# A change to a kernel

A Trainium2 kernel in raw Bass for eight cores. Each change is traced through the code before it is run; then its result is given, and at the end why.

## The inputs

From the reference program:

~~~python
kernel_name = 'mk_sandwich_d1_jaxref_2048_308333'
def setup_inputs(seed: int = 0):
    np.random.seed(seed)
    _w = jnp.asarray
    def _L0_attn_setup():
        import jax, jax.numpy as jnp
        import numpy as np
        B, S, DM = (2, 2048, 2048)
        H, KVH, HD = (16, 4, 128)
        REP = H // KVH
        ROPE_BASE = 10000.0
        EPS = 1e-06
        def _rope_tables(seq_len, dim):
            inv_freq = 1.0 / ROPE_BASE ** (jnp.arange(0, dim, 2, dtype=jnp.float32) / dim)
            t = jnp.arange(seq_len, dtype=jnp.float32)
            freqs = jnp.outer(t, inv_freq)
            emb = jnp.concatenate([freqs, freqs], -1)
            return (jnp.cos(emb), jnp.sin(emb))
        def _rotate_half(x):
            d = x.shape[-1] // 2
            return jnp.concatenate([-x[..., d:], x[..., :d]], axis=-1)
        key = jax.random.key(seed)
        k0, k1, k2, k3, k4 = jax.random.split(key, 5)
        w = lambda k, o, i: jax.random.normal(k, (o, i), jnp.float32) * (1.0 / np.sqrt(i))
        return {'x': jax.random.normal(k0, (B, S, DM), jnp.float32), 'Wq': w(k1, H * HD, DM), 'Wk': w(k2, KVH * HD, DM), 'Wv': w(k3, KVH * HD, DM), 'Wo': w(k4, DM, H * HD)}
    _L0_attn_in = _L0_attn_setup()
    def _L0_ffn_setup():
        import jax, jax.numpy as jnp
        import numpy as np
        EPS = 1e-08
        def _quantize(w):
            gamma = jnp.mean(jnp.abs(w))
            return jnp.clip(jnp.round(w / (gamma + EPS)), -1.0, 1.0)
        def _bitlinear(x, w):
            return jnp.matmul(x, _quantize(w).T)
        key = jax.random.key(seed)
        k1, k2, k3, k4 = jax.random.split(key, 4)
        d, h = (2048, 5632)
        x = jax.random.normal(k1, (4, 2048, d), dtype=jnp.float32)
        w1 = jax.random.normal(k2, (h, d), dtype=jnp.float32)
        w2 = jax.random.normal(k3, (h, d), dtype=jnp.float32)
        w3 = jax.random.normal(k4, (d, h), dtype=jnp.float32)
        return {'x': x, 'w1': w1, 'w2': w2, 'w3': w3}
    _L0_ffn_in = _L0_ffn_setup()
    _d = {
        "L0_attn_x": _L0_attn_in["x"],
        "L0_attn_Wq": _L0_attn_in["Wq"],
        "L0_attn_Wk": _L0_attn_in["Wk"],
        "L0_attn_Wv": _L0_attn_in["Wv"],
        "L0_attn_Wo": _L0_attn_in["Wo"],
        "L0_ffn_w1": _L0_ffn_in["w1"],
        "L0_ffn_w2": _L0_ffn_in["w2"],
        "L0_ffn_w3": _L0_ffn_in["w3"],
    }
    _x0 = _d["L0_attn_x"]
    _d["L0_attn_x"] = jax.random.normal(jax.random.fold_in(jax.random.key(seed), 1), (8, 2048, 2048), dtype=_x0.dtype)
    del _x0
    return _d
~~~

## The kernel

This version passes the check below. Parts that the changes do not touch are left out, as marked.

~~~python
import numpy as np
import ml_dtypes
from contextlib import ExitStack
import concourse.bass as bass
import concourse.mybir as mybir
from concourse.bass_utils import run_bass_kernel_spmd
from concourse.alu_op_type import AluOpType as OP
F32 = mybir.dt.float32
BF16 = mybir.dt.bfloat16
FP8 = mybir.dt.float8e4
AF = mybir.ActivationFunctionType
AXL = mybir.AxisListType
BF = ml_dtypes.bfloat16
S, D, HD = 2048, 2048, 128
NT = 16
HFF = 5632
NHC = HFF // 128
NW = HFF * D
# ... lines 19 to 24 stand in the diff
KF = 131072
VT = 147456
RING = 163840
WB = 180224
CS = 188416
TMP = 196608
FIX = 208896
W3Q = 65536
HIDO = 155648
QS = 188416
SB = 200704
SIG = 204800
HID0 = 163840
HID1 = 0
X1D = 24576
OD = 40960
class Pieces:
    def __init__(self):
        self.rows = []
        self.at = {}
# ... lines 45 to 51 stand in the diff
            self.at.setdefault(place, []).append(n)
            tot[eng] += 1
            self.cnt.append(dict(tot))
            if kind != "gam":
                self.cast[(kind, idx)] = tot[eng]
        def gamma(place, engs):
            for e in engs:
                k = next(gam, None)
                if k is not None:
                    put(place, e, "gam", k)
        for c in range(8):
            put(("x", 0), "A", "wv", c)
# ... lines 64 to 70 stand in the diff
            if 13 <= r < 17:
                strip = r - 13
            elif 29 <= r < 33:
                strip = 4 + r - 29
            elif 45 <= r < 49:
                strip = 8 + r - 45
            elif 56 <= r < 60:
                strip = 12 + r - 56
            if strip is not None:
                put(("u", r), "A", "wq", 2 * strip)
                put(("u", r), "A", "wq", 2 * strip + 1)
                gamma(("u", r), "D")
            elif r >= 68:
# ... lines 84 to 97 stand in the diff
PC = Pieces()
NPC = len(PC.rows)
NRA, NRD = PC.cnt[-1]["A"], PC.cnt[-1]["D"]
def q_unit(r):
    if r < 16:
        return r % 4, r // 4
# ... lines 104 to 122 stand in the diff
            sl = n % 2 if n < 4 else (n - 2) % 3
            seen[sl] += 1
            self.slot.append(sl)
            self.use.append(seen[sl])
            self.prev.append(last[sl])
            last[sl] = n
# ... lines 129 to 135 stand in the diff
def build_nc():
    nc = bass.Bass("TRN2", target_bir_lowering=False)
    def ext(name, shape, dt=F32):
        return nc.dram_tensor(name, shape, dt, kind="ExternalInput").ap()
    x0 = ext("x0", [S, D])
    wqk = ext("wqk", [20, 2, 128, 1024])
    wv = ext("wv", [8, 128, 1024])
    wo = ext("wo", [16, 2, 128, 1024])
    w1s = ext("w1s", [NHC, 128, 2048])
    w2s = ext("w2s", [NHC, 128, 2048])
    w3s = ext("w3s", [NHC, 128, 2048])
    cosd = ext("cosd", [128, S], BF16)
    sind = ext("sind", [128, S], BF16)
    cst = ext("cst", [128, 512], BF16)
    y = nc.dram_tensor("y", [S, D], F32, kind="ExternalOutput").ap()
    x1s = nc.dram_tensor("x1s", [S, D], F32, kind="Internal").ap()
    hids = nc.dram_tensor("hids", [8, 128, NHC, 256], BF16, kind="Internal").ap()
    with ExitStack() as ctx:
        big = ctx.enter_context(nc.sbuf_tensor("arena", [128, ARENA_F32], F32))
        psa = ctx.enter_context(nc.psum_tensor("psa", [128, 2048], F32))
        psb = ctx.enter_context(nc.psum_tensor("psb", [128, 2048], F32))
        arena = big[:]
        def sem(name):
            return ctx.enter_context(nc.semaphore(name))
        def f32(off, cols):
            return arena[:, off // 4:off // 4 + cols]
# ... lines 162 to 165 left out
        def bank(k, c0=0, n=512):
            t = psa if k < 4 else psb
            return t[:, 512 * (k % 4) + c0:512 * (k % 4) + c0 + n]
        def bank16(k):
            return bank(k).bitcast(BF16)
        def after(eng, s, n):
            if n > 0:
                eng.wait_ge(s, n)
# ... lines 174 to 192 left out
        gcol = f32(FIX + 1024, 220)
        onesf = f32(FIX + 1904, 128)
        stats = [f32(FIX + 2416 + 96 * n, 24) for n in range(2)]
        col = f32(FIX + 2608, 64)
        mv = [col[:, 2 * n:2 * n + 2] for n in range(2)]
        lnv = [col[:, 4 + n:5 + n] for n in range(2)]
        rstd = [col[:, 6 + n:7 + n] for n in range(2)]
        mv2, lnv2, rstd2 = col[:, 8:10], col[:, 10:11], col[:, 11:12]
        nmr = col[:, 12:13]
        eps_ln, eps_ln4, eps_at = col[:, 13:14], col[:, 14:15], col[:, 15:16]
        gsum = col[:, 16:19]
        thr = col[:, 20:26]
        wo_t = b16(XN, 16 * 2048).rearrange("p (c o) -> p c o", o=2048)
        ob = [f32(KF + 8192 * n, 2048) for n in range(2)]
        xr = [f32(VT + 8192 * n, 2048) for n in range(2)]
        cring = [f32(RING + 8192 * n, 2048) for n in range(3)]
# ... lines 209 to 214 stand in the diff
                b16(HID1, NHC * 256).rearrange("p (h t) -> p h t", t=256)]
        x1d = [f32(X1D + 8192 * n, 2048) for n in range(2)]
        od = [f32(OD + 8192 * n, 2048) for n in range(2)]
        def strip(g, h):
            if g == 3:
                return b16([WB, WB + 4096, KF, KF + 4096][h], 2048)
            return b16(49152 + 4096 * h, 2048)
        def unit_strip(r):
            return strip(None if r < 16 else (r - 16) // 16, r % 4)
        def qchunk(g, i):
            return q_all[:, 4 * g:4 * g + 4, 128 * i:128 * i + 128]
        def hv(ap):
            return ap.rearrange("p (h t) -> p h t", t=128)
        x_ld = [sem(f"x_ld{n}") for n in range(4)]
        c_ld = sem("cst_ld")
        cs_ld = sem("cossin_ld")
        r_ld = [sem(f"ring_ld{n}") for n in range(4)]
        r_act, r_dve = sem("ring_act"), sem("ring_dve")
        setup = sem("setup")
        a_bn, a_stat, a_ln, a_rstd = sem("a_bn"), sem("a_stat"), sem("a_ln"), sem("a_rstd")
        a_xn, a_tr, a_xnt = sem("a_xn"), sem("a_tr"), sem("a_xnt")
        a_pv, a_v = sem("a_pv"), sem("a_v")
        a_p, a_qb, a_cs, a_rot = sem("a_p"), sem("a_qb"), sem("a_cs"), sem("a_rot")
        a_exp, a_min, a_fin = sem("a_exp"), sem("a_min"), sem("a_fin")
        t_s, t_m, t_nd, t_ln, t_x = sem("t_s"), sem("t_m"), sem("t_nd"), sem("t_ln"), sem("t_x")
        t_o, t_sc, t_st = sem("t_o"), sem("t_sc"), sem("t_st")
        t_kt, t_ke = sem("t_kt"), sem("t_ke")
        xr_ld = [sem(f"xr_ld{n}") for n in range(2)]
        x1_st = [sem(f"x1_st{n}") for n in range(2)]
        b_u, b_cp, b_bn, b_st1, b_ln1 = sem("b_u"), sem("b_cp"), sem("b_bn"), sem("b_st1"), sem("b_ln1")
        b_r1, b_nm, b_xb, b_x1 = sem("b_r1"), sem("b_nm"), sem("b_xb"), sem("b_x1")
        b_bn2, b_st2, b_ln2, b_r2 = sem("b_bn2"), sem("b_st2"), sem("b_ln2"), sem("b_r2")
# ... lines 247 to 253 stand in the diff
        h_first = sem("hid_first")
        x1_ld = [sem(f"x1_ld{n}") for n in range(2)]
# ... lines 256 to 261 stand in the diff
        ND = [sum(parts(t) for t in range(k)) for k in range(NT + 1)]
        block = ctx.enter_context(nc.Block())
        @block.sync
        def _(sp):
            def load_piece(n):
                _, kind, k = PC.rows[n]
                if kind == "wv":
                    src = wv[k]
                elif kind == "wk":
                    src = wqk[k // 2, k % 2]
                elif kind == "wq":
                    src = wqk[4 + k // 2, k % 2]
                elif kind == "wo":
                    src = wo[k // 2, k % 2]
                else:
                    w = w1s if k < 88 else w2s
                    src = w[(k % 88) // 2, :, 1024 * (k % 2):1024 * (k % 2) + 1024]
                if n >= 4:
                    if PC.rows[n - 4][0] == "A":
                        sp.wait_ge(r_act, PC.cnt[n - 4]["A"])
                    else:
                        sp.wait_ge(r_dve, PC.cnt[n - 4]["D"])
                sp.dma_start(out=ring[n % 4], in_=src).then_inc(r_ld[n % 4], 16)
            def load_pieces(place):
                for n in PC.at.get(place, []):
                    load_piece(n)
            sp.dma_start(out=cst_t, in_=cst).then_inc(c_ld, 16)
            load_pieces(("x", 0))
            for i in range(1, NT):
                if i == 8:
                    sp.dma_start(out=cos_t, in_=cosd).then_inc(cs_ld, 16)
                if i == 9:
                    sp.dma_start(out=sin_t, in_=sind).then_inc(cs_ld, 16)
                load_pieces(("x", i))
            for r in range(NU):
                load_pieces(("u", r))
            for n in range(4):
                load_pieces(("t", n))
# ... lines 300 to 306 stand in the diff
                if p is None:
                    if SC.slot[n] < 2:
                        sp.wait_ge(r_act, NRA)
# ... lines 310 to 315 stand in the diff
                    sp.wait_ge(c_sgn, SC.signs[SC.rows[p]])
                sl = SC.slot[n]
                sp.dma_start(out=cring[sl], in_=src).then_inc(s_ld[sl], 16)
            for i in range(NT):
                load_pieces(("b", i))
            for n in range(len(SC.rows)):
                load_strip(n)
            def load_x1(t):
                if t < 2:
                    sp.wait_ge(c_u, len(UNITS))
                    sp.wait_ge(x1_st[t], 128)
                else:
                    sp.wait_ge(d_y, ND[t - 1])
                sp.dma_start(out=x1d[t % 2], in_=x1s[128 * t:128 * t + 128, :]).then_inc(x1_ld[t % 2], 16)
            sp.wait_ge(h_st[0], 16 * 20)
            sp.wait_ge(h_st[1], 16 * 20)
            sp.wait_ge(c_sgn, 2 * NHC + NHC)
            sp.dma_start(out=hbuf[0][:, 0:40], in_=hids[0, :, 0:40]).then_inc(h_first, 16)
            sp.wait_ge(h_st[0], 16 * 22)
            sp.wait_ge(h_st[1], 16 * 22)
            sp.dma_start(out=hbuf[0][:, 40:44], in_=hids[0, :, 40:44]).then_inc(h_ld[0], 16)
            load_x1(0)
            sp.dma_start(out=hbuf[1], in_=hids[1]).then_inc(h_ld[1], 16)
            load_x1(1)
            for t in range(2, NT):
                if t % 2 == 0 and t + 2 < NT:
                    sp.wait_ge(d_u, 4 * t)
                    sp.dma_start(out=hbuf[(t // 2 + 1) % 2], in_=hids[t // 2 + 1]).then_inc(
                        h_ld[(t // 2 + 1) % 2], 16)
                load_x1(t)
            sp.wait_ge(y_st[0], 16 * 8)
            sp.wait_ge(y_st[1], 16 * (7 + 4))
        @block.gpsimd
        def _(pool):
            for i in range(NT):
                after(pool, a_xn, i - 3)
# ... lines 352 to 355 left out
            for i in range(NT):
                pool.wait_ge(b_x1, i + 1)
                pool.dma_start(out=x1s[128 * i:128 * i + 128, :], in_=ob[i % 2]).then_inc(x1_st[i % 2], 16)
# ... lines 359 to 361 left out
            for hc in range(NHC):
                pool.wait_ge(c_hid, 4 * hc + 4)
                pool.dma_start(out=hids[:, :, hc, :].rearrange("a p t -> p a t"),
                               in_=hout[hc % 2].rearrange("p (a t) -> p a t", t=256)).then_inc(h_st[hc % 2], 16)
            for t in range(NT):
                n = D // parts(t)
# ... lines 368 to 372 left out
        def _(pe):
            def transposes(src, banks, s, first_wait):
                for half in range(2):
                    first_wait(half)
                    for k in range(8):
                        d = 8 * half + k
                        mm = pe.transpose(bank16(banks[half])[:, 128 * k:128 * k + 128],
                                          src[:, 128 * d:128 * d + 128], ident)
                    mm.then_inc(s, 1)
            def t1(i):
# ... lines 383 to 385 left out
                def banks_free(half):
                    after(pe, a_xnt, 2 * (i - 2) + half + 1)
                transposes(xnb[i % 2], (4, 5) if i % 2 == 0 else (6, 7), a_tr, banks_free)
            def v_unit(i):
                pe.wait_ge(a_xnt, 2 * i + 2)
                if i == 0:
                    pe.wait_ge(r_act, PC.cast[("wv", 7)])
                after(pe, a_v, i - 1)
                for d in range(16):
                    mm = pe.matmul(bank(i % 2), xn_all[:, i // 4, d, 128 * (i % 4):128 * (i % 4) + 128],
                                   wvb[:, 512 * d:512 * d + 512], start=(d == 0), stop=(d == 15))
                mm.then_inc(a_pv, 1)
# ... lines 398 to 402 left out
            def unit_mms(r, d0, d1):
                w = unit_strip(r)
                tb = q_unit(r)[1]
                for d in range(d0, d1):
                    mm = pe.matmul(bank(r % 2), w[:, 128 * d:128 * d + 128], xn_all[:, tb, d],
                                   start=(d == 0), stop=(d == 15))
                return mm
            def rot(r):
                pe.wait_ge(a_cs, r + 1)
                after(pe, a_fin, r)
                pe.matmul(bank(2), ident, qc, start=True, stop=False)
                pe.matmul(bank(2), perm, qs, start=False, stop=True).then_inc(a_rot, 1)
            def scores(j):
                g, i = j // 16, j % 16
                pe.wait_ge(a_fin, 16 + 16 * g + 4 * (i // 4) + 4)
                after(pe, t_m, j)
                pe.matmul(bank(3), kf_all[:, g, 128 * i:128 * i + 128], qchunk(g, i),
                          start=True, stop=True).then_inc(t_s, 1)
            def state(j):
# ... lines 422 to 428 left out
                pe.matmul(bank(6, 0, 128), kt, v_all[:, i, 128 * g:128 * g + 128],
                          start=(i == 0), stop=False, skip_group_check=True)
                pe.matmul(bank(6, 128, 128), kt, ones,
                          start=False, stop=False, skip_group_check=True).then_inc(t_sc, 1)
            def num_den(j):
                g, i = j // 16, j % 16
                pe.wait_ge(t_m, j + 1)
                after(pe, t_o, j)
                if i > 0:
                    pe.wait_ge(t_st, upd_count(j - 1))
                pe.matmul(bank(4), v_all[:, i, 128 * g:128 * g + 128], sm[j % 2],
                          start=True, stop=(i == 0))
                if i > 0:
                    pe.matmul(bank(4), st[(j - 1) % 2][:, 0:128], qchunk(g, i), start=False, stop=True)
                after(pe, t_x, j)
                mm = pe.matmul(bank(5), ones, sm[j % 2], start=True, stop=(i == 0))
                if i > 0:
                    mm = pe.matmul(bank(5), st[(j - 1) % 2][:, 128:256], qchunk(g, i),
                                   start=False, stop=True)
                mm.then_inc(t_nd, 1)
            def k_tokens(b):
                after(pe, t_ke, b)
                pe.wait_ge(a_fin, 16)
                for k in range(4):
                    i = 4 * (b % 4) + k
                    mm = pe.transpose(bank16(7)[:, 128 * k:128 * k + 128],
                                      kf_all[:, b // 4, 128 * i:128 * i + 128], ident)
                mm.then_inc(t_kt, 1)
            for r in range(NU):
                sidx, tb = q_unit(r)
                if r < 16:
                    pe.wait_ge(r_act, PC.cast[("wk", 2 * sidx + 1)])
                    pe.wait_ge(a_xnt, 8 * tb + 8)
                elif tb == 0:
                    pe.wait_ge(r_act, PC.cast[("wq", 2 * (sidx - 4) + 1)])
# ... lines 464 to 483 left out
            def wo_mm(i, oc, b, u):
                return pe.matmul(bank(BR[u % 6]), q_all[:, oc, 128 * i:128 * i + 128],
# ... lines 486 to 488 left out
            for n in range(7):
# ... lines 490 to 502 left out
                for oc in range(oc_next, oc_next + (4 if n == 6 else 2)):
                    pe.wait_ge(r_act, PC.cast[("wo", 2 * oc + 1)])
                    for b in ([0, 1, 3] if n == 0 else range(4)):
                        mm = wo_mm(0, oc, b, b)
                        if oc == 15:
                            mm.then_inc(b_u, 1)
                oc_next += 2
            def t2(i, banks):
                pe.wait_ge(b_xn, i + 1)
                def banks_free(half):
                    after(pe, b_xnt, 2 * (i - 1) + half + 1)
                transposes(xn2[i % 2], banks, b_tr, banks_free)
            xn2 = xnb
            for i in range(1, NT):
                if i == 1:
                    pe.wait_ge(t_o, 64)
                    pe.wait_ge(t_m, 64)
                for b in range(4):
                    u = 4 * i + b
                    after(pe, b_cp, u - 5)
                    for oc in range(16):
                        mm = wo_mm(i, oc, b, u)
                    mm.then_inc(b_u, 1)
                if i == 1:
                    pe.wait_ge(t_x, 64)
                    pe.wait_ge(t_st, 60)
# ... lines 529 to 565 stand in the diff
                return pe.matmul(bank(4 * (t % 2) + b), hbuf[(t // 2) % 2][:, hc, 128 * (t % 2):128 * (t % 2) + 128],
                                 w3q[:, hc, 512 * b:512 * b + 512], start=(hc == 0), stop=(hc == NHC - 1))
            for t in range(NT):
                if t == 0:
                    pe.wait_ge(c_sig, 4 * NHC)
                    pe.wait_ge(c_q, 3 * NHC)
                    pe.wait_ge(h_first, 16)
                    for hc in range(NHC):
                        if hc == 40:
                            pe.wait_ge(h_ld[0], 16)
                        for b in range(4):
                            mm = ffn2_mm(0, b, hc)
                            if hc == NHC - 1:
                                mm.then_inc(d_u, 1)
# ... lines 580 to 583 left out
                if t == 1:
                    pe.wait_ge(c_hid, 4 * NHC)
                for b in range(4):
                    after(pe, d_cp, 4 * (t - 2) + b + 1)
                    for hc in range(NHC):
                        mm = ffn2_mm(t, b, hc)
                    mm.then_inc(d_u, 1)
        @block.scalar
        def _(act):
            def use_pieces(place):
                for n in PC.of(place, "A"):
                    _, kind, k = PC.rows[n]
                    act.wait_ge(r_ld[n % 4], 16 * (n // 4 + 1))
                    src = ring[n % 4]
                    if kind == "gam":
                        act.activation(src, src, AF.Abs, accum_out=gcol[:, k:k + 1]).then_inc(r_act, 1)
                        continue
                    if kind == "wv":
                        dst = wvb[:, 1024 * k:1024 * k + 1024]
                    elif kind == "wk":
                        dst = strip(None, k // 2)[:, 1024 * (k % 2):1024 * (k % 2) + 1024]
                    elif kind == "wq":
# ... lines 606 to 608 left out
                        elif h < 2:
# ... lines 610 to 616 left out
                    act.copy(dst, src).then_inc(r_act, 1)
# ... lines 618 to 627 left out
            def copy_v(i):
                act.wait_ge(a_pv, i + 1)
                act.copy(v_all[:, i], bank(i % 2)).then_inc(a_v, 1)
# ... lines 631 to 642 left out
            def copy_qb(r):
                act.wait_ge(a_p, r + 1)
                after(act, a_cs, r - 1)
                act.copy(qb[r % 2], bank(r % 2)).then_inc(a_qb, 1)
            def exp_r(r):
                act.wait_ge(a_rot, r + 1)
                after(act, a_fin, r)
                act.activation(ex, bank(2), AF.Exp).then_inc(a_exp, 1)
            def recip(j):
                act.wait_ge(t_nd, j + 1)
                after(act, t_o, j)
                act.activation(rc, bank(5), AF.Ln, bias=eps_at).then_inc(t_ln, 1)
# ... lines 655 to 664 left out
            def copy_o(i, b):
                u = 4 * i + b
                act.wait_ge(b_u, u + 1)
                if b == 0:
                    if i < 2:
                        act.wait_ge(t_s, 64)
                    else:
                        act.wait_ge(x1_st[i % 2], 16 * (i // 2))
                        act.wait_ge(b_xn, i - 1)
                act.copy(ob[i % 2][:, 512 * b:512 * b + 512], bank(BR[u % 6])).then_inc(b_cp, 1)
# ... lines 675 to 683 left out
            def rstd_x1(i):
                act.wait_ge(b_st2, i + 1)
                act.activation(lnv2, mv2[:, 1:2], AF.Ln, bias=eps_ln4, scale=4.0).then_inc(b_ln2, 1)
                act.wait_ge(b_ln2, i + 1)
                act.activation(rstd2, lnv2, AF.Exp, scale=-0.5).then_inc(b_r2, 1)
            def evict2(i):
                for half in range(2):
                    act.wait_ge(b_tr, 2 * i + half + 1)
                    act.copy(q_all[:, 8 * half:8 * half + 8, 128 * i:128 * i + 128],
                             hv(bank16(((5, 6) if i < 15 else (3, 7))[half]))).then_inc(b_xnt, 1)
            def signs(row):
                kind, k = row
                n = SC.n[row]
                c = SC.signs[row]
# ... lines 698 to 713 stand in the diff
                after(act, c_q, c - 1)
                act.activation(sb, src, AF.Sign, bias=thr[:, 2 * w + 1:2 * w + 2]).then_inc(c_sgn, 1)
            for b in range(4):
                copy_o(0, b)
            use_pieces(("b", 0))
            for i in range(1, NT + 1):
                rstd_o(i - 1)
                if i >= 2:
                    evict2(i - 2)
                x_bias(i - 1)
                if i < NT:
                    copy_o(i, 0)
                    copy_o(i, 1)
                rstd_x1(i - 1)
                if i < NT:
                    copy_o(i, 2)
                    copy_o(i, 3)
                    use_pieces(("b", i))
                if i >= 14:
                    signs(("q", i - 14))
# ... lines 734 to 754 stand in the diff
                if b == 0:
                    after(act, y_st[t % 2], 16 * (t // 2))
                    if t < 2:
                        act.wait_ge(c_u, len(UNITS))
                act.copy(od[t % 2][:, 512 * b:512 * b + 512], bank(4 * (t % 2) + b)).then_inc(d_cp, 1)
            def rstd_d(t):
                act.wait_ge(d_st, t + 1)
                act.activation(lnv[0], mv[0][:, 1:2], AF.Ln, bias=eps_ln4).then_inc(d_ln, 1)
                act.wait_ge(d_ln, t + 1)
                act.activation(rstd[0], lnv[0], AF.Exp, scale=-0.5).then_inc(d_r, 1)
            def bias_d(t):
                act.wait_ge(d_nm, t + 1)
                act.wait_ge(x1_ld[t % 2], 16 * (t // 2 + 1))
                n = D // parts(t)
                for c in range(0, D, n):
# ... lines 770 to 781 left out
        def _(dve):
# ... lines 783 to 785 left out
            dve.memset(gcol, 0.0)
            dve.memset(onesf, 1.0).then_inc(setup, 1)
            def use_pieces(place):
                for n in PC.of(place, "D"):
                    k = PC.rows[n][2]
                    dve.wait_ge(r_ld[n % 4], 16 * (n // 4 + 1))
                    dve.reduce_sum(gcol[:, k:k + 1], ring[n % 4], axis=AXL.X,
                                   apply_absolute_value=True).then_inc(r_dve, 1)
            def bn(src, st_, b, s):
                return dve.bn_stats(st_[:, 6 * b:6 * b + 6], src[:, 512 * b:512 * b + 512]).then_inc(s, 1)
# ... lines 796 to 801 left out
            def norm1(i):
                dve.wait_ge(a_rstd, i + 1)
                after(dve, a_tr, 2 * (i - 1))
                dve.tensor_scalar(xnb[i % 2], xb[i % 4], mv[i % 2][:, 0:1], rstd[i % 2],
                                  OP.subtract, OP.mult).then_inc(a_xn, 1)
# ... lines 807 to 812 left out
            def cos_sin(r):
                tb = q_unit(r)[1]
# ... lines 815 to 817 left out
                after(dve, a_rot, r)
                dve.tensor_tensor(qc, qb[r % 2], cos_t[:, 512 * tb:512 * tb + 512], OP.mult)
                dve.tensor_tensor(qs, qb[r % 2], sin_t[:, 512 * tb:512 * tb + 512], OP.mult).then_inc(a_cs, 1)
            def clip(r):
                dve.wait_ge(a_exp, r + 1)
                dve.tensor_scalar(ex, ex, 1.0, None, OP.min).then_inc(a_min, 1)
            def elu1(r):
                sidx, tb = q_unit(r)
                dst = (kf_all[:, sidx] if sidx < 4 else q_all[:, sidx - 4])[:, 512 * tb:512 * tb + 512]
                dve.wait_ge(a_min, r + 1)
                dve.scalar_tensor_tensor(dst, bank(2), 1.0, ex, OP.add, OP.max).then_inc(a_fin, 1)
            def masked(j):
                dve.wait_ge(t_s, j + 1)
                after(dve, t_nd, j - 1)
                dve.tensor_tensor(hv(sm[j % 2]), hv(bank(3)),
                                  mask[:, None, :].to_broadcast([128, 4, 128]), OP.mult).then_inc(t_m, 1)
            def state_copy(j):
# ... lines 835 to 837 left out
                after(dve, t_nd, j)
                dve.tensor_copy(st[j % 2], bank(6, 0, 256)).then_inc(t_st, 1)
            def attn_out(j):
                dve.wait_ge(t_x, j + 1)
                dve.tensor_tensor(qchunk(j // 16, j % 16), hv(bank(4)), hv(rc), OP.mult).then_inc(t_o, 1)
            def k_tokens(b):
                dve.wait_ge(t_kt, b + 1)
                after(dve, t_sc, upd_count(4 * b - 5) if b >= 2 else 0)
# ... lines 846 to 864 left out
            def stat_o(i, b):
                dve.wait_ge(b_cp, 4 * i + b + 1)
                bn(ob[i % 2], stats[0], b, b_bn)
            def aggr_o(i):
                dve.wait_ge(b_bn, 4 * i + 4)
                dve.bn_aggr(mv[0], stats[0]).then_inc(b_st1, 1)
            def neg_mean(i):
                dve.wait_ge(b_r1, i + 1)
                dve.tensor_scalar(nmr, mv[0][:, 0:1], rstd[0], -1.0, OP.mult, OP.mult).then_inc(b_nm, 1)
            def x1_tile(i):
                dve.wait_ge(b_xb, i + 1)
                dve.scalar_tensor_tensor(ob[i % 2], ob[i % 2], rstd[0], xr[i % 2],
                                         OP.mult, OP.add).then_inc(b_x1, 1)
                dve.wait_ge(b_x1, i + 1)
                for b in range(4):
# ... lines 880 to 885 stand in the diff
                    dve.wait_ge(b_tr, 2 * (i - 1))
                else:
                    dve.wait_ge(a_p, NU)
                dve.tensor_scalar(xnb[i % 2], ob[i % 2], mv2[:, 0:1], rstd2,
                                  OP.subtract, OP.mult).then_inc(b_xn, 1)
            for b in range(3):
                stat_o(0, b)
            use_pieces(("b", 0))
            for i in range(1, NT + 1):
                stat_o(i - 1, 3)
                aggr_o(i - 1)
                neg_mean(i - 1)
                x1_tile(i - 1)
                if i < NT:
                    stat_o(i, 0)
                    stat_o(i, 1)
                norm2(i - 1)
                if i < NT:
# ... lines 904 to 921 stand in the diff
                    dve.tensor_tensor(qst[s % 3], qst[s % 3], sb, OP.add).then_inc(c_q, 1)
            def add_signs(row):
                dve.wait_ge(c_sgn, SC.signs[row])
                dst = qst[row[1] % 3] if row[0] == "q" else w3q[:, row[1]]
# ... lines 926 to 962 stand in the diff
                bn(od[t % 2], stats[0], b, d_bn)
            def finish(t):
                dve.wait_ge(d_bn, 4 * t + 4)
                dve.bn_aggr(mv[0], stats[0]).then_inc(d_st, 1)
                dve.wait_ge(d_r, t + 1)
                dve.tensor_scalar(nmr, mv[0][:, 0:1], rstd[0], -1.0, OP.mult, OP.mult).then_inc(d_nm, 1)
                n = D // parts(t)
                for k in range(parts(t)):
                    dve.wait_ge(d_xb, ND[t] + k + 1)
                    dve.scalar_tensor_tensor(od[t % 2][:, n * k:n * k + n], od[t % 2][:, n * k:n * k + n],
                                             rstd[0], x1d[t % 2][:, n * k:n * k + n],
                                             OP.mult, OP.add).then_inc(d_y, 1)
            for t in range(NT):
                for b in range(4):
# ... lines 977 to 979 left out
def _host_pack(Wq, Wk, Wv, Wo, w1, w2, w3):
# ... lines 981 to 987 left out
    w1p = np.ascontiguousarray(
        f(w1).reshape(NHC, 128, 16, 128).transpose(0, 3, 2, 1)).reshape(NHC, 128, 2048)
    w2p = np.ascontiguousarray(
        f(w2).reshape(NHC, 128, 16, 128).transpose(0, 3, 2, 1)).reshape(NHC, 128, 2048)
    w3p = np.ascontiguousarray(f(w3).reshape(D, NHC, 128).transpose(1, 2, 0))
# ... lines 993 to 1007 left out
def kernel(L0_attn_x, L0_attn_Wq, L0_attn_Wk, L0_attn_Wv, L0_attn_Wo,
# ... lines 1009 to 1014 left out
    shared = dict(wqk=wqk, wv=wvp, wo=wop, w1s=w1p, w2s=w2p, w3s=w3p, cosd=cos, sind=sin, cst=cst)
    in_maps = [dict(x0=np.ascontiguousarray(x[c]), **shared) for c in range(8)]
    res = run_bass_kernel_spmd(nc, in_maps, core_ids=list(range(8)))
    return np.stack([np.asarray(r["y"], np.float32) for r in res.results], 0)
~~~

## The check

Each version is built for the chip and then run in the instruction-level simulator with its race detector on. The run must end, and the outputs must be finite and agree with the reference within bounds. A version can fail by a data race, a semaphore race, a deadlock, NaN or inf, wrong values, a read of memory that it has not written, or a refusal by the build. The simulator fills memory that was never written with NaN and refuses most reads of bytes that still belong to an earlier tile.

## Change 1, to the kernel above

~~~diff
--- before.py
+++ after.py
@@ -19,6 +19,8 @@
 EPS_LN, EPS_ATT, EPS_Q = 1e-5, 1e-6, 1e-8
 NU = 80
 LAG = 22
+NA = 10
+NW2A = 28
 ARENA_F32 = 52984
 Q0 = 0
 XN = 65536
@@ -45,7 +47,7 @@
         self.cnt = []
         self.cast = {}
         tot = {"A": 0, "D": 0}
-        gam = iter(range(176))
+        gam = iter(range(88 + 2 * NW2A))
         def put(place, eng, kind, idx):
             n = len(self.rows)
             self.rows.append((eng, kind, idx))
@@ -64,7 +66,7 @@
         for i in range(1, NT):
             if 4 <= i < 12:
                 put(("x", i), "A", "wk", i - 4)
-            if i >= 6:
+            if i >= 8:
                 gamma(("x", i), "A")
         for r in range(NU):
             strip = None
@@ -84,14 +86,14 @@
                 put(("u", r), "A", "wo", 2 * (r - 68))
                 put(("u", r), "A", "wo", 2 * (r - 68) + 1)
             elif r >= LAG and r % 2:
-                gamma(("u", r), "ADA")
+                gamma(("u", r), "A")
             else:
                 gamma(("u", r), "AD")
         for n in range(4):
             put(("t", n), "A", "wo", 24 + 2 * n)
             put(("t", n), "A", "wo", 25 + 2 * n)
         for i in range(NT):
-            gamma(("b", i), "ADA")
+            gamma(("b", i), "ADA" if i % 2 == 0 else "AD")
         assert next(gam, None) is None
     def of(self, place, eng):
         return [n for n in self.at.get(place, []) if self.rows[n][0] == eng]
@@ -104,19 +106,35 @@
     return 4 + 4 * ((r - 16) // 16) + r % 4, (r // 4) % 4
 def upd_count(j):
     return 15 * (j // 16) + min(j % 16 + 1, 15)
-UNITS = [(0, 0), (0, 1), (0, 2), (1, 0), (1, 1), (1, 2), (0, 3), (1, 3)]
-for _s in range(2, 2 * NHC):
+SEQ = ([2 * h for h in range(NA)] + [2 * h + 1 for h in range(NA)] + list(range(2 * NA, 2 * NHC)))
+POS = {s: p for p, s in enumerate(SEQ)}
+UNITS = [(0, 0), (0, 1), (0, 2), (2, 0), (2, 1), (2, 2), (0, 3), (2, 3)]
+for _s in SEQ[2:]:
     UNITS += [(_s, _t) for _t in range(4)]
 UIDX = {u: n for n, u in enumerate(UNITS)}
-G3_AT = {h: [k for k in range(3 * h, 3 * h + 3) if k < NHC] for h in range(15)}
-Q3_AT = {16 + h: [2 * h, 2 * h + 1] for h in range(22)}
+GATES = [(s // 2, t) for s, t in UNITS if s % 2 == 0]
+GIDX = {g: n for n, g in enumerate(GATES)}
+def unit_bank(s, tb):
+    return 4 * ((s // 2 if s // 2 < NA else s) % 2) + tb
+PREV_USER = {}
+_last = {}
+for _u in UNITS:
+    PREV_USER[_u] = _last.get(unit_bank(*_u))
+    _last[unit_bank(*_u)] = _u
+NG2 = NHC - NW2A
+G2_AT = {p: [NW2A + 2 * p, NW2A + 2 * p + 1] for p in range(NG2 // 2)}
+G3_AT = {p: [k for k in range(3 * (p - 10) // 2, 3 * (p - 9) // 2) if k < NHC] for p in range(10, 40)}
+P_G2, P_G3 = 8, 40
+Q3_AT = {p: [p - 42] for p in range(42, 42 + NHC)}
 class Strips:
     def __init__(self):
         self.rows = [("q", 0), ("q", 1), ("q", 2), ("q", 3)]
-        for h in range(NHC):
-            self.rows += [("g", k) for k in G3_AT.get(h, [])]
-            self.rows += [("w", k) for k in Q3_AT.get(h, [])]
-            self.rows += [("q", 2 * h + 4 + k) for k in range(2) if h + 2 < NHC]
+        for p in range(2 * NHC):
+            self.rows += [("h", k) for k in G2_AT.get(p, [])]
+            self.rows += [("g", k) for k in G3_AT.get(p, [])]
+            self.rows += [("w", k) for k in Q3_AT.get(p + 1, [])]
+            if p + 4 < 2 * NHC:
+                self.rows.append(("q", p + 4))
         self.slot, self.use, self.prev = [], [], []
         seen, last = [0, 0, 0], [None, None, None]
         for n in range(len(self.rows)):
@@ -129,7 +147,7 @@
         self.n = {row: n for n, row in enumerate(self.rows)}
         self.signs, c = {}, 0
         for row in self.rows:
-            if row[0] != "g":
+            if row[0] in "qw":
                 c += 1
                 self.signs[row] = c
 SC = Strips()
@@ -209,6 +227,7 @@
         qst = [b16(QS + 4096 * n, 2048) for n in range(3)]
         sb = b16(SB, 2048)
         sig = [f32(SIG + 2048 * n, 512) for n in range(2)]
+        gate = [f32(W3Q + 8192 * n, 2048) for n in range(NA)]
         hout = [b16(HIDO + 4096 * n, 2048) for n in range(2)]
         w3q = f8(W3Q, NHC * 2048).rearrange("p (h o) -> p h o", o=2048)
         hbuf = [b16(HID0, NHC * 256).rearrange("p (h t) -> p h t", t=256),
@@ -247,7 +266,7 @@
         b_xn, b_tr, b_xnt = sem("b_xn"), sem("b_tr"), sem("b_xnt")
         g_sum, g_mm, g_thr = sem("g_sum"), sem("g_mm"), sem("g_thr")
         s_ld = [sem(f"strip_ld{n}") for n in range(3)]
-        c_sgn, c_q, c_g3 = sem("c_sgn"), sem("c_q"), sem("c_g3")
+        c_sgn, c_q, c_g2, c_g3 = sem("c_sgn"), sem("c_q"), sem("c_g2"), sem("c_g3")
         c_u, c_sig, c_hid = sem("c_u"), sem("c_sig"), sem("c_hid")
         h_st = [sem(f"hid_st{n}") for n in range(2)]
         h_ld = [sem(f"hid_ld{n}") for n in range(2)]
@@ -256,6 +275,10 @@
         d_u, d_cp, d_bn, d_st, d_ln = sem("d_u"), sem("d_cp"), sem("d_bn"), sem("d_st"), sem("d_ln")
         d_r, d_nm, d_xb, d_y = sem("d_r"), sem("d_nm"), sem("d_xb"), sem("d_y")
         y_st = [sem(f"y_st{n}") for n in range(2)]
+        def gate_tile(hc, tb):
+            if hc < NA:
+                return gate[hc][:, 512 * tb:512 * tb + 512]
+            return sig[(4 * hc + tb) % 2]
         BR = [0, 1, 2, 7, 3, 4]
         def parts(t):
             return 4 if t == NT - 1 else 1
@@ -300,7 +323,9 @@
             def load_strip(n):
                 kind, k = SC.rows[n]
                 if kind == "q":
-                    src = (w1s if k % 2 == 0 else w2s)[k // 2]
+                    src = (w1s if SEQ[k] % 2 == 0 else w2s)[SEQ[k] // 2]
+                elif kind == "h":
+                    src = w2s[k]
                 else:
                     src = w3s[k]
                 p = SC.prev[n]
@@ -310,6 +335,8 @@
                         sp.wait_ge(r_dve, NRD)
                     else:
                         sp.wait_ge(b_tr, 32)
+                elif SC.rows[p][0] == "h":
+                    sp.wait_ge(c_g2, SC.rows[p][1] - NW2A + 1)
                 elif SC.rows[p][0] == "g":
                     sp.wait_ge(c_g3, SC.rows[p][1] + 1)
                 else:
@@ -529,37 +556,43 @@
                 if i == 13:
                     pe.wait_ge(b_xnt, 24)
                     pe.wait_ge(g_sum, 1)
-                    pe.matmul(bank(5, 0, 2), onesf, gsum[:, 0:2], start=True, stop=True).then_inc(g_mm, 1)
+                    pe.matmul(bank(5, 0, 1), onesf, gsum[:, 0:1], start=True, stop=True).then_inc(g_mm, 1)
                     pe.wait_ge(g_thr, 1)
                 t2(i - 1, (5, 6))
             for s, tb in UNITS:
-                hc, k = s // 2, s % 2
-                if (s, tb) == (1, 1):
+                p = POS[s]
+                if (s, tb) == (2, 1):
                     t2(15, (3, 7))
                 if (s, tb) == (0, 0):
                     pe.wait_ge(b_xnt, 24)
-                if (s, tb) == (1, 1):
+                if (s, tb) == (2, 1):
                     pe.wait_ge(b_xnt, 30)
                 if (s, tb) == (0, 3):
                     pe.wait_ge(b_xnt, 32)
-                if s == 0:
-                    if tb < 3:
-                        pe.wait_ge(b_cp, 61 + tb)
+                if s == 0 and tb < 3:
+                    pe.wait_ge(b_cp, 61 + tb)
                 if tb == 0:
-                    pe.wait_ge(c_q, SC.signs[("q", s)])
-                if hc >= 1:
-                    if k == 0:
-                        pe.wait_ge(c_sig, 4 * (hc - 1) + tb + 1)
+                    pe.wait_ge(c_q, SC.signs[("q", p)])
+                prev = PREV_USER[(s, tb)]
+                if prev is not None:
+                    if prev[0] % 2 == 0:
+                        pe.wait_ge(c_sig, GIDX[(prev[0] // 2, tb)] + 1)
                     else:
-                        pe.wait_ge(c_hid, 4 * (hc - 1) + tb + 1)
-                if hc == 15 and k == 0 and tb == 2:
-                    pe.wait_ge(c_hid, 4 * (hc - 1) + 1)
+                        pe.wait_ge(c_hid, 4 * (prev[0] // 2) + tb + 1)
+                if p == P_G2 and tb == 2:
+                    pe.wait_ge(c_sig, GIDX[(p - 1, 0)] + 1)
                     pe.wait_ge(g_sum, 2)
+                    pe.matmul(bank(4, 0, 1), onesf, gsum[:, 1:2], start=True, stop=True).then_inc(g_mm, 1)
+                if p == P_G2 + 1 and tb == 0:
+                    pe.wait_ge(g_thr, 2)
+                if p == P_G3 and tb == 2:
+                    pe.wait_ge(c_hid, 4 * (p // 2 - 1) + 1)
+                    pe.wait_ge(g_sum, 3)
                     pe.matmul(bank(4, 0, 1), onesf, gsum[:, 2:3], start=True, stop=True).then_inc(g_mm, 1)
-                if hc == 15 and k == 1 and tb == 0:
-                    pe.wait_ge(g_thr, 2)
+                if p == P_G3 + 1 and tb == 0:
+                    pe.wait_ge(g_thr, 3)
                 for d in range(16):
-                    mm = pe.matmul(bank(4 * k + tb), qst[s % 3][:, 128 * d:128 * d + 128],
+                    mm = pe.matmul(bank(unit_bank(s, tb)), qst[p % 3][:, 128 * d:128 * d + 128],
                                    q_all[:, d, 512 * tb:512 * tb + 512], start=(d == 0), stop=(d == 15))
                 mm.then_inc(c_u, 1)
             def ffn2_mm(t, b, hc):
@@ -698,16 +731,19 @@
                 act.wait_ge(s_ld[SC.slot[n]], 16 * SC.use[n])
                 src = cring[SC.slot[n]]
                 if kind == "q":
-                    w = k % 2
+                    w = SEQ[k] % 2
                     if k == 0:
                         act.wait_ge(g_thr, 1)
+                    if k == NA:
+                        act.wait_ge(g_thr, 2)
                     if k >= 3:
-                        act.wait_ge(c_u, max(UIDX[(k - 3, t)] for t in range(4)) + 1)
+                        act.wait_ge(c_u, max(UIDX[(SEQ[k - 3], t)] for t in range(4)) + 1)
                     dst = qst[k % 3]
                 else:
                     w = 2
                     if k == 0:
-                        act.wait_ge(g_thr, 2)
+                        act.wait_ge(g_thr, 3)
+                        act.wait_ge(c_hid, 4 * NA)
                     dst = w3q[:, k]
                 act.activation(dst, src, AF.Sign, bias=thr[:, 2 * w:2 * w + 1],
                                saturate=False if kind == "w" else None)
@@ -734,21 +770,25 @@
             def sigmoid(hc, tb):
                 n = 4 * hc + tb
                 act.wait_ge(c_u, UIDX[(2 * hc, tb)] + 1)
-                after(act, c_hid, n - 1)
-                act.activation(sig[n % 2], bank(tb), AF.Sigmoid).then_inc(c_sig, 1)
+                if hc >= NA:
+                    act.wait_ge(c_hid, n - 1)
+                act.activation(gate_tile(hc, tb), bank(unit_bank(2 * hc, tb)), AF.Sigmoid).then_inc(c_sig, 1)
+            for tb in range(3):
+                sigmoid(0, tb)
             evict2(15)
-            for hc in range(NHC):
-                for tb in range(2):
-                    sigmoid(hc, tb)
-                if hc == 0:
-                    signs(("q", 3))
-                else:
-                    for k in range(2):
-                        if hc + 1 < NHC:
-                            signs(("q", 2 * hc + 2 + k))
-                for tb in range(2, 4):
-                    sigmoid(hc, tb)
-                for k in Q3_AT.get(hc, []):
+            for hc, tb in GATES[3:8]:
+                sigmoid(hc, tb)
+            for p in range(1, 2 * NHC):
+                gate_here = p >= 2 and SEQ[p] % 2 == 0
+                if gate_here:
+                    sigmoid(SEQ[p] // 2, 0)
+                    sigmoid(SEQ[p] // 2, 1)
+                if p + 2 < 2 * NHC:
+                    signs(("q", p + 2))
+                if gate_here:
+                    sigmoid(SEQ[p] // 2, 2)
+                    sigmoid(SEQ[p] // 2, 3)
+                for k in Q3_AT.get(p, []):
                     signs(("w", k))
             def copy_d(t, b):
                 act.wait_ge(d_u, 4 * t + b + 1)
@@ -880,6 +920,12 @@
                     bn(ob[i % 2], stats[1], b, b_bn2)
                 dve.wait_ge(b_bn2, 4 * i + 4)
                 dve.bn_aggr(mv2, stats[1]).then_inc(b_st2, 1)
+            def threshold(w, bk, n):
+                dve.wait_ge(g_mm, n)
+                dve.tensor_scalar(thr[:, 2 * w:2 * w + 1], bank(bk, 0, 1), 0.5 / NW, 0.5 * EPS_Q,
+                                  OP.mult, OP.add)
+                dve.tensor_scalar(thr[:, 2 * w + 1:2 * w + 2], bank(bk, 0, 1), -0.5 / NW, -0.5 * EPS_Q,
+                                  OP.mult, OP.add).then_inc(g_thr, 1)
             def norm2(i):
                 dve.wait_ge(b_r2, i + 1)
                 if i >= 2:
@@ -904,18 +950,12 @@
                     stat_o(i, 2)
                     use_pieces(("b", i))
                 if i == 12:
-                    dve.wait_ge(r_act, NRA)
-                    dve.wait_ge(r_dve, NRD)
-                    dve.reduce_sum(gsum[:, 0:1], gcol[:, 0:88], axis=AXL.X)
-                    dve.reduce_sum(gsum[:, 1:2], gcol[:, 88:176], axis=AXL.X).then_inc(g_sum, 1)
+                    last = max(n for n in range(NPC) if PC.rows[n][1:] == ("gam", 87))
+                    dve.wait_ge(r_act, PC.cnt[last]["A"])
+                    dve.wait_ge(r_dve, PC.cnt[last]["D"])
+                    dve.reduce_sum(gsum[:, 0:1], gcol[:, 0:88], axis=AXL.X).then_inc(g_sum, 1)
                 if i == 13:
-                    dve.wait_ge(g_mm, 1)
-                    for w in range(2):
-                        for sgn in range(2):
-                            f = 0.5 - sgn
-                            ins = dve.tensor_scalar(thr[:, 2 * w + sgn:2 * w + sgn + 1], bank(5, w, 1),
-                                                    f / NW, f * EPS_Q, OP.mult, OP.add)
-                    ins.then_inc(g_thr, 1)
+                    threshold(0, 5, 1)
                 if i >= 14:
                     s = i - 14
                     dve.wait_ge(c_sgn, SC.signs[("q", s)])
@@ -926,37 +966,44 @@
                 dve.tensor_tensor(dst, dst, sb, OP.add,
                                   saturate=None if row[0] == "q" else False).then_inc(c_q, 1)
             def hidden(hc, tb):
-                n = 4 * hc + tb
                 dve.wait_ge(c_u, UIDX[(2 * hc + 1, tb)] + 1)
-                dve.wait_ge(c_sig, n + 1)
+                dve.wait_ge(c_sig, GIDX[(hc, tb)] + 1)
                 if tb == 0:
                     after(dve, h_st[hc % 2], 16 * (hc // 2))
-                dve.tensor_tensor(hout[hc % 2][:, 512 * tb:512 * tb + 512], bank(4 + tb), sig[n % 2],
-                                  OP.mult).then_inc(c_hid, 1)
-            for hc in range(NHC):
-                hidden(hc, 0)
-                hidden(hc, 1)
-                if hc == 0:
-                    add_signs(("q", 3))
-                else:
-                    for k in range(2):
-                        if hc + 1 < NHC:
-                            add_signs(("q", 2 * hc + 2 + k))
-                hidden(hc, 2)
-                hidden(hc, 3)
-                for k in G3_AT.get(hc, []):
-                    n = SC.n[("g", k)]
-                    dve.wait_ge(s_ld[SC.slot[n]], 16 * SC.use[n])
-                    dve.reduce_sum(gcol[:, 176 + k:177 + k], cring[SC.slot[n]], axis=AXL.X,
-                                   apply_absolute_value=True).then_inc(c_g3, 1)
-                if hc == 14:
+                dve.tensor_tensor(hout[hc % 2][:, 512 * tb:512 * tb + 512], bank(unit_bank(2 * hc + 1, tb)),
+                                  gate_tile(hc, tb), OP.mult).then_inc(c_hid, 1)
+            def abs_sum(row, c, done):
+                n = SC.n[row]
+                dve.wait_ge(s_ld[SC.slot[n]], 16 * SC.use[n])
+                dve.reduce_sum(gcol[:, c:c + 1], cring[SC.slot[n]], axis=AXL.X,
+                               apply_absolute_value=True).then_inc(done, 1)
+            for p in range(2 * NHC):
+                hc, value = SEQ[p] // 2, SEQ[p] % 2 == 1
+                if value:
+                    hidden(hc, 0)
+                    hidden(hc, 1)
+                if p >= 1 and p + 2 < 2 * NHC:
+                    add_signs(("q", p + 2))
+                if value:
+                    hidden(hc, 2)
+                    hidden(hc, 3)
+                for k in G2_AT.get(p, []):
+                    abs_sum(("h", k), 88 + 2 * NW2A + k - NW2A, c_g2)
+                for k in G3_AT.get(p, []):
+                    abs_sum(("g", k), 176 + k, c_g3)
+                if p == P_G2 - 1:
+                    dve.wait_ge(r_act, NRA)
+                    dve.wait_ge(r_dve, NRD)
+                    dve.wait_ge(c_g2, NG2)
+                    dve.reduce_sum(gsum[:, 1:2], gcol[:, 88:176], axis=AXL.X).then_inc(g_sum, 1)
+                if p == P_G2:
+                    threshold(1, 4, 2)
+                if p == P_G3 - 1:
                     dve.wait_ge(c_g3, NHC)
                     dve.reduce_sum(gsum[:, 2:3], gcol[:, 176:220], axis=AXL.X).then_inc(g_sum, 1)
-                    dve.wait_ge(g_mm, 2)
-                    dve.tensor_scalar(thr[:, 4:5], bank(4, 0, 1), 0.5 / NW, 0.5 * EPS_Q, OP.mult, OP.add)
-                    dve.tensor_scalar(thr[:, 5:6], bank(4, 0, 1), -0.5 / NW, -0.5 * EPS_Q,
-                                      OP.mult, OP.add).then_inc(g_thr, 1)
-                for k in Q3_AT.get(hc, []):
+                if p == P_G3:
+                    threshold(2, 4, 3)
+                for k in Q3_AT.get(p, []):
                     add_signs(("w", k))
             def stat_d(t, b):
                 dve.wait_ge(d_cp, 4 * t + b + 1)
~~~

### Trace

1. The hunks, in the diff's order.
   - Constants NA=10, NW2A=28.
   - Pieces: the gamma count falls from 176 to 88+56=144, and placements are thinned.
   - SEQ, POS, GATES, `unit_bank` and PREV_USER are new, and UNITS is rewritten. G3_AT and Q3_AT are rekeyed by position, and G2_AT is new. Strips gain "h" rows, and `signs` counts only "q" and "w".
   - `gate` holds ten f32 tiles at W3Q. Semaphore c_g2 and `gate_tile` are added.
   - SP `load_strip`: SEQ-mapped sources and a wait on c_g2.
   - PE: the w1 threshold matmul shrinks to one column. The unit loop is rewritten, with threshold matmuls into bank 4 at p=8 and p=40.
   - ACT: `signs` waits move, `sigmoid` writes gate tiles, and the loop runs over p.
   - DVE: `threshold` is added, gsum is split in three, and the loop runs over p.

2. Gamma counts. Columns 0..87 belong to w1 and 88..143 to w2 chunks 0..27, two each. "h" rows k=28..43 write `88 + 2 * NW2A + k - NW2A`, which is 144..159. Columns 160..175 keep the `memset(gcol, 0.0)` value, so the 88:176 sum is complete. Placements: x 8..15 give 8. In the u loop, r=0..67 less the 16 strip rows leaves 52 rows. Of these, odd r from 23 up take one each and the others two each. The strip rows 13..16, 29..32, 45..48 and 56..59 take one each. Odd r in 23..67 number 23, less 6 odd strip rows (29, 31, 45, 47, 57, 59), so 17 rows of one and 35 rows of two: 17+70+16=103. The b rows give 8*3+8*2=40. The total is 151, against 144 needed; the iterator simply runs out, so the assertion holds.

3. SEQ. Positions 0..9 are gates 0,2,..,18; positions 10..19 are values 1,3,..,19; from 20 on, position equals s. `unit_bank` for s<20 alternates on hc: gate 8 (s=16) uses banks 0..3, and gate 7 uses 4..7. PREV_USER for (4,tb) is (0,tb), so PE waits `c_sig` at GIDX[(0,tb)]+1. The bank handover is ordered.

4. Could the opening units lock up around `t2(15,(3,7))`? PE issues (0,0),(0,1),(0,2),(2,0), then t2(15). ACT runs sigmoid(0,0..2), which need c_u 1..3, then `evict2(15)`. PE then waits b_xnt 30 and later 32. GATES[3:8] is (1,0),(1,1),(1,2),(0,3),(1,3), the same order as c_u 4..8. No cycle forms here.

5. Gate tile space. 65536+10*8192=147456 and the w3q buffer ends at 155648, so the gates lie under w3q rows 0..39. `act.wait_ge(c_hid, 4 * NA)` precedes the first "w" sign, so every gate read is over by then. Gates 0..7 overlay `wo_t`, whose last reader is PE's tile-15 matmul. ACT writes only after c_u, and the Trainium skill's tensor-engine page says matmuls complete in program order, which closes those eight.

6. Gates 8 and 9 cover 131072..147456, which is `ob[0]` and `ob[1]`. Pool's last two `x1s` stores read those bytes. `copy_o` waits x1_st only to 112, and SP's wait to 128 comes after all strips. Does anything on ACT's path to gate 8 wait for the store? c_u comes from PE, which waits c_q, c_sig, g_thr and b_xnt. The first `hidden`, hence the first h_st chain, comes at p=10. No printed wait orders store 14 before sigmoid(8,0), nor store 15 before sigmoid(9,0). Pool lines 359 to 361 are left out, but a wait there would reach ACT only through h_st, which is too late. This is an unordered overlap, with much work in between.

7. The w2 threshold. DVE at the end of p=7 waits c_g2 16 (G2_AT p=0..7 gives two rows each) and increments g_sum to 2. PE at p=8, tb=2 waits the c_sig of (7,0) and g_sum 2, then writes bank 4 and increments g_mm to 2. Bank 4 has no other open use at that point. The remaining link is `threshold(1, 4, 2)` on DVE, raising g_thr to 2.

8. Who waits for g_thr 2? ACT in `signs`: `if k == NA: act.wait_ge(g_thr, 2)`, with k the position, so for ("q",10). ACT calls `signs(("q", p + 2))`, so that is its p=8 trip. PE waits g_thr 2 at p=9, tb=0.

9. Where does DVE reach `threshold(1, 4, 2)`? On its p=8 trip the value branch is skipped (SEQ[8]=16). Next is `if p >= 1 and p + 2 < 2 * NHC: add_signs(("q", p + 2))`, which is `add_signs(("q", 10))`. Only after that, past the G2_AT and G3_AT loops, comes `if p == P_G2: threshold(1, 4, 2)`. Is `add_signs` blocking? It begins `dve.wait_ge(c_sgn, SC.signs[row])`. Among the rows before q10 only q rows count, as the first "w" comes from `Q3_AT.get(p + 1)` at p=41. So signs[q10]=11.

10. Can c_sgn reach 11 otherwise? q0..q9 give 10, and each "q" adds one increment, on the second Sign activation. The eleventh is q10's own, behind ACT's wait for g_thr 2. g_thr has only two increments by this stage: `threshold(0, 5, 1)` at i=13, and `threshold(1, 4, 2)`, which stands behind DVE's wait for c_sgn 11. Each queue executes its waits in program order, so ACT waits for DVE and DVE for ACT. This cycle does not depend on timing.

11. Could an off-by-one place the wait elsewhere? The third threshold gives a comparison: DVE runs `threshold(2, 4, 3)` in p=40, and w0 is first signed at p=42, so that one precedes its use by two trips. For w2 the first use is q10, signed at p=8, the same trip as the threshold and ahead of it. The cycle stands. PE stops too: at p=9 it waits g_thr 2, and SP soon runs out of free strip slots.

12. Other places, briefly. `thr` columns 2..3 would be written before use if the trip completed. DVE reading bank 4 would come after g_mm. sig for hc>=10 is protected by `c_hid` n-1.

13. Ranking. The step 6 overlap is possible: sigmoid(8,0) runs before ACT's stop, but the store was issued about eight units earlier, and gate 9 is never reached. The step 10 cycle is certain on every schedule. The forecast is that the run stops at position 8, with ACT on g_thr and DVE on c_sgn.

Verdict before the run: it deadlocks (chance of passing: 3 in 100).

### Result

The version failed with a data race.

~~~text
RaceCondition: Single-core race (core 0)
WRITE(arena) without proper synchronization with prior op READ(arena) that updates x1_st0 to 128, but this WRITE only waited on x1_st0 >= 112. The prior op is SDMA packets on SWDGE queue 0 (qPoolDynamic) engines 0,1,2,3,4,5,6,7,8,9,10,11,12,13,14,15 (#46 on engine 0).
Prior Instruction I-1011 :  PL DMACopy out=[dt.float32@x1s_set+3670016:[[2048, 128], [1, 2048]]] in=[dt.float32@arena_set+32768:[[52984, 128], [1, 2048]]] queue=qPoolDynamic mode=Copy oob_is_err=True cce_op=AluOpType.bypass single_packet=False ant_dge_precooked=False  update:S[x1_st0]+=16
Current Instruction I-16707 : ACT Activation out=[dt.float32@arena_set+32768:[[52984, 128], [1, 512]]] in=[dt.float32@psa_set:[[2048, 128], [1, 512]], 0, 1, 0] func=ActivationFunctionType.Sigmoid  update:S[c_sig]++1
~~~

## Trying a fix

Step 6 found it: the write at `arena_set+32768` is `gate[8]` over `ob[0]`, read by store 14, with `x1_st0` awaited only to 112, not 128. Gate 9 has the same gap with `x1_st1`. Step 10's separate cycle also needs `threshold(1, 4, 2)` before `add_signs` of ("q", 10).

~~~diff
--- before.py
+++ after.py
@@ -771,4 +771,6 @@
                 n = 4 * hc + tb
                 act.wait_ge(c_u, UIDX[(2 * hc, tb)] + 1)
+                if tb == 0 and 8 <= hc < NA:
+                    act.wait_ge(x1_st[hc % 2], 128)
                 if hc >= NA:
                     act.wait_ge(c_hid, n - 1)
@@ -983,4 +985,6 @@
                     hidden(hc, 0)
                     hidden(hc, 1)
+                if p == P_G2:
+                    threshold(1, 4, 2)
                 if p >= 1 and p + 2 < 2 * NHC:
                     add_signs(("q", p + 2))
@@ -997,6 +1001,4 @@
                     dve.wait_ge(c_g2, NG2)
                     dve.reduce_sum(gsum[:, 1:2], gcol[:, 88:176], axis=AXL.X).then_inc(g_sum, 1)
-                if p == P_G2:
-                    threshold(1, 4, 2)
                 if p == P_G3 - 1:
                     dve.wait_ge(c_g3, NHC)
~~~

Eight stores per parity bring each `x1_st` to 128, so both gate tiles wait for their last store. The moved threshold needs `g_mm` 2; PE gets there with q8, the second `g_sum` and gate 7's first sigmoid, none of which needs q10. The third threshold already precedes w0. Left are slot reuse around the new "h" rows and overlaps on left-out lines; neither showed a cycle in the printed code, so a pass is likely. Chance of passing: 85 in 100.

The patched version deadlocked.

~~~text
DeadlockException: Deadlock detected!
simulate(): machine quiescent with 5 timeline(s) still parked — deadlock:
  Core 0: DVE waits for ACT, ACT waits for DVE.
  Core 0: DVE is stuck at I-20319 (EventSemaphore, just before kernel.py:968): c_sgn (Sem165) is 45 and must be >= 46. ACT I-17049 (Activation, kernel.py:751) would add 1, but comes 10 instructions after I-17039, where ACT is stuck; 86 more instructions would add to it.
  Core 0: ACT is stuck at I-17039 (EventSemaphore, just before kernel.py:777): c_hid (Sem171) is 84 and must be >= 85. DVE I-20324 (TensorTensor, kernel.py:975) would add 1, but comes 5 instructions after I-20319, where DVE is stuck; 91 more instructions would add to it.
[cut]
~~~

### A second try, on top of the first

The race report and the position 8 stop are gone; a second cycle that they hid shows at position 42. Rows q0 to q44 give `c_sgn` 45, so DVE waits in `add_signs` for w0, row 46. ACT has run `sigmoid(21, 0)`, `sigmoid(21, 1)` and signed q44. Its `sigmoid(21, 2)` has n = 4 * 21 + 2 = 86 and waits for `c_hid` 85, which `hidden(21, 0)` adds on DVE at position 43, behind w0. ACT signs w0 only after `sigmoid(21, 3)`. The change brought this in by splitting gate and value into separate trips while the "w" signs stayed last in ACT's trip. All even positions from 42 to 84 share it. The "w" signs must precede the third sigmoid; moving them on ACT leaves DVE's order and the rows' load order alone.

~~~diff
--- before.py
+++ after.py
@@ -788,9 +788,9 @@
                 if p + 2 < 2 * NHC:
                     signs(("q", p + 2))
+                for k in Q3_AT.get(p, []):
+                    signs(("w", k))
                 if gate_here:
                     sigmoid(SEQ[p] // 2, 2)
                     sigmoid(SEQ[p] // 2, 3)
-                for k in Q3_AT.get(p, []):
-                    signs(("w", k))
             def copy_d(t, b):
                 act.wait_ge(d_u, 4 * t + b + 1)
~~~

At an even position ACT now signs q and w, DVE adds both, and `hidden` at the next position can release the third sigmoid. The w0 sign needs q44 added, `c_hid` 40 and `g_thr` 3, all reachable without that sigmoid. Odd positions keep their order, and rows are still signed in load order. What remains is a race in the later phase that the stop may have hidden, or an accuracy error. Chance of passing: 86 in 100.

The patched version passed the check.

The run passed with all four hunks in; no run tested the threshold move alone, and the patched version was not run on a chip. The patch cures the faults. At even positions from 42 to 84, gate tiles 2 and 3 now come behind ACT's "w" signs. Two phrases need correction. The first try's list that begins "Left are" was incomplete: it named slot reuse and left-out lines, but the position 42 cycle was left too, and it stood in printed lines. "the position 8 stop are gone" names a stop predicted in step 10, which no run had shown.

## Why change 1 failed

An engine's write over bytes that a DMA reads must be ordered after that DMA has finished reading, for example by its full count, or that of a later DMA on the same queue and engines, awaited on the engine's own queue or elsewhere by a wait that leads to the write; the message judges by that DMA's own count, and the Trainium skill's DMA page gives the full completion count as the order that a kernel author has. Before the change no such wait was needed in `sigmoid`, which wrote only `sig`.

The second rule is that two in-order queues lock when each holds the other's next increment behind its own wait. Before the change, ACT ran all four sigmoids of an `hc` and DVE all four `hidden` calls before either reached the "w" rows, so `c_hid` n - 1 never stood across them. The w2 threshold was set at i = 13, before any row was signed.

On a chip a late store could send sigmoid values to `x1s`. The long gap makes that unlikely, but the ordering is truly absent; not run.

The trace in hindsight. Step 6 had the exact pair: "No printed wait orders store 14 before sigmoid(8,0)". Step 13 lost it by calling the overlap "possible" and ranking the deadlock above it. It assumed that elapsed work counts as order, yet a missing wait does not depend on timing, and the message shows that the race detector judges by waits. The order on ACT was printed: in the trip p = 8, `sigmoid(SEQ[p] // 2, 0)` is issued before `signs(("q", p + 2))`, where ACT would stop at `act.wait_ge(g_thr, 2)`. The race is therefore met first.

Step 13 also says "eight units"; eight positions of four make 32 units before (16, 0).

The cycle of steps 8 to 10 stands on the printed lines, but no run reached it. The patched version lacks it, because DVE calls `threshold(1, 4, 2)` ahead of `add_signs(("q", p + 2))`.

The trace missed the cycle at position 42. Step 11 checked w0 against its threshold only, and step 12 took the `c_hid` n - 1 wait as protection of `sig` without asking what DVE must pass to raise that count. The "w" rows stand between.

To carry over. When a new buffer overlays one that a DMA still reads, compute the count to which that DMA brings its semaphore and look for a wait of at least that value, or for the full count of a later DMA on the same queue and engines, ordered before the first write, on the writing queue or on a queue whose later increment the writer awaits; if there is none, and nothing else orders the write after that read, rank the race by its place on the writing queue against any later deadlock, not by how much work lies between. When a loop's trips are split or reordered, walk both queues through one trip of each kind, and for each wait list what the other queue must pass before it raises the count.
